# A change to a kernel

A Trainium2 kernel in Tile for eight cores. Each change is traced through the code before it is run; then its result is given, and at the end why.

## The inputs

From the reference program:

~~~python
kernel_name = 'mk_seq_postln_d1_jaxref_r4_1978d0'
~~~

The reference program's inputs, by name, type and shape, before any split over the cores:

~~~text
L0_attn_x: bfloat16 [4, 1024, 256]
L0_attn_Wq: bfloat16 [256, 256]
L0_attn_Wk: bfloat16 [256, 256]
L0_attn_Wv: bfloat16 [256, 256]
L0_attn_Wfc: bfloat16 [256, 256]
L0_ffn_router_weight: bfloat16 [32, 256]
L0_ffn_router_bias: bfloat16 [32]
L0_ffn_gate_w: bfloat16 [32, 128, 256]
L0_ffn_up_w: bfloat16 [32, 128, 256]
L0_ffn_down_w: bfloat16 [32, 256, 128]
L0_ffn_shared_gate_w: bfloat16 [256, 256]
L0_ffn_shared_up_w: bfloat16 [256, 256]
L0_ffn_shared_down_w: bfloat16 [256, 256]
~~~

## The kernel

This version passes the check below. Parts that the changes do not touch are left out, as marked.

~~~python
import concourse.bass as bass
from concourse import mybir
from concourse.masks import make_identity
BF = mybir.dt.bfloat16
F32 = mybir.dt.float32
F16 = mybir.dt.float16
I32 = mybir.dt.int32
AF = mybir.ActivationFunctionType
OP = mybir.AluOpType
AX = mybir.AxisListType
def input_shard_spec():
    return {"L0_attn_x": (("core_a", "core_b"), "hbm", None)}
def layernorm(nc, sm, h, out, mag, tag, nb=4):
    st = sm.tile([128, nb, 6], F32, name="st" + tag)
    mv = sm.tile([128, nb, 2], F32, name="mv" + tag)
    for j in range(nb):
        nc.vector.bn_stats(out=st[:, j, :], in_=h(j))
    for j in range(nb):
        nc.vector.bn_aggr(out=mv[:, j, :], in_=st[:, j, :])
    ve = sm.tile([128, nb], F32, name="ve" + tag)
    nc.vector.tensor_scalar(out=ve[:], in0=mv[:, :, 1], scalar1=1e-5, scalar2=None, op0=OP.add)
    rs = sm.tile([128, nb], F32, name="rs" + tag)
    nc.gpsimd.tensor_tensor(out=rs[:], in0=ve[:], in1=mag[:, 0:nb], op=OP.pow)
    nm = sm.tile([128, nb], F32, name="nm" + tag)
# ... lines 25 to 31 left out
def kernel(tc, ins, outs):
    nc = tc.nc
    out = outs[0]
    V, A, G, PE = nc.vector, nc.scalar, nc.gpsimd, nc.tensor
# ... lines 36 to 39 left out
    with tc.sbuf_pool(name="sb", bufs=1) as sb, tc.sbuf_pool(name="sm", bufs=1) as sm, \
            tc.tile_pool(name="dr", bufs=1, space=bass.MemoryType.DRAM) as dr, tc.sbuf_pool(name="wk", bufs=3) as wk:
        abp = tc.sbuf_pool(name="ab", bufs=1)
        ab = abp.__enter__()
        xp_ = ab.tile([128, 4, 256], BF, name="xp_")
        wq = ab.tile([128, 2, 256], BF, name="wq")
        wkk = ab.tile([128, 2, 256], BF, name="wkk")
        wv = ab.tile([128, 2, 256], BF, name="wv")
        rb1 = sm.tile([128, 32], BF, name="rb1")
        A.dma_start(out=xp_[:], in_=x.rearrange("(j p) c -> p j c", p=128))
        nc.sync.dma_start(out=wq[:], in_=ins["L0_attn_Wq"][:, :].rearrange("(b p) c -> p b c", p=128))
        A.dma_start(out=wkk[:], in_=ins["L0_attn_Wk"][:, :].rearrange("(b p) c -> p b c", p=128))
        nc.sync.dma_start(out=wv[:], in_=ins["L0_attn_Wv"][:, :].rearrange("(b p) c -> p b c", p=128))
        A.dma_start(out=rb1[:], in_=ins["L0_ffn_router_bias"][:].unsqueeze(0).to_broadcast([128, 32]))
        xT = sb.tile([128, 2, 512], BF, name="xT")
        WqkT = ab.tile([128, 2, 512], BF, name="WqkT")
        WvP = ab.tile([128, 2, 16, 2, 16], BF, name="WvP")
        WfT = ab.tile([128, 2, 256], BF, name="WfT")
        WrT = sb.tile([128, 2, 32], BF, name="WrT")
        sgT = sb.tile([128, 2, 256], BF, name="sgT")
        suT = sb.tile([128, 2, 256], BF, name="suT")
        sdT = sb.tile([128, 2, 256], BF, name="sdT")
        GT = sb.tile([128, 2, 4096], BF, name="GT")
        UT = sb.tile([128, 2, 4096], BF, name="UT")
        DT = sb.tile([128, 8192], BF, name="DT")
# ... lines 65 to 76 left out
        idb = sb.tile([128, 128], BF, name="idb")
        make_identity(nc, idb[:])
        pi = sm.tile([128, 1], I32, name="pi")
        G.iota(pi[:], pattern=[[0, 1]], base=0, channel_multiplier=1)
        WfP = ab.tile([128, 2, 16, 256], BF, name="WfP")
        G.memset(WfP[:].rearrange("p a b c -> p (a b c)").bitcast(F32), 0.0)
        wz = ab.tile([128, 512], BF, name="wz")
        V.memset(wz[:], 0.0)
        mag = sm.tile([128, 4], F32, name="mag")
        V.memset(mag[:], -0.5)
        dum = sm.tile([128, 4], F32, name="dum")
        A.activation(dum[:], mag[:], AF.Exp)
        idh = sb.tile([128, 128], F16, name="idh")
        V.tensor_copy(idh[:], idb[:])
        pb = sm.tile([128, 2], I32, name="pb")
        V.tensor_single_scalar(out=pb[:, 0:1], in_=pi[:], scalar=1, op=OP.bitwise_and)
        V.tensor_single_scalar(out=pb[:, 1:2], in_=pi[:], scalar=16, op=OP.bitwise_and)
        mo = sm.tile([128, 2], F32, name="mo")
        ms = sm.tile([128, 2], F32, name="ms")
        V.tensor_copy(mo[:, 1:2], pb[:, 0:1])
        rcol = sm.tile([128, 1], F32, name="rcol")
        pr = sm.tile([128, 1], I32, name="pr")
        V.tensor_single_scalar(out=pr[:], in_=pi[:], scalar=31, op=OP.bitwise_and)
        V.tensor_scalar(out=rcol[:], in0=pr[:], scalar1=1.0, scalar2=None, op0=OP.add)
        V.tensor_scalar(out=ms[:, 1:2], in0=pb[:, 1:2], scalar1=0.0625, scalar2=None, op0=OP.mult)
        V.tensor_scalar(out=mo[:, 0:1], in0=mo[:, 1:2], scalar1=-1.0, scalar2=1.0, op0=OP.mult, op1=OP.add)
        V.tensor_scalar(out=ms[:, 0:1], in0=ms[:, 1:2], scalar1=-1.0, scalar2=1.0, op0=OP.mult, op1=OP.add)
        wfd = dr.tile([256, 256], BF, name="wfd")
        G.dma_start(out=wfd[:, :].rearrange("(k p) o -> p k o", p=128), in_=WfT[:])
# ... lines 106 to 109 left out
        ng = sm.tile([128, 32], I32, name="ng")
        G.iota(ng[:], pattern=[[1, 32]], base=0, channel_multiplier=0)
        nidx = sm.tile([128, 32], F32, name="nidx")
        G.tensor_scalar(out=nidx[:], in0=ng[:], scalar1=-1e-30, scalar2=None, op0=OP.mult)
        io32 = sm.tile([32, 32], F32, name="io32")
        G.tensor_copy(io32[:], ng[0:32, :])
        ecol = sm.tile([32, 1], F16, name="ecol")
        G.tensor_copy(ecol[:], pi[0:32, :])
        tri = sm.tile([128, 128], F16, name="tri")
        G.memset(tri[:], 1.0)
        G.affine_select(out=tri[:], in_=tri[:], pattern=[[1, 128]], compare_op=OP.is_ge, fill=0.0, base=0,
                        channel_multiplier=-1)
        onm = sm.tile([128, 128], F16, name="onm")
        G.memset(onm[:], 1.0)
        s4 = sm.tile([32, 1], F32, name="s4")
        G.tensor_scalar(out=s4[:], in0=pi[0:32, :], scalar1=3.5, scalar2=None, op0=OP.is_lt)
        adc = sm.tile([32, 1], F32, name="adc")
        G.tensor_scalar(out=adc[:], in0=pi[0:32, :], scalar1=-1.0 / 64, scalar2=None, op0=OP.mult)
        s4m = sm.tile([32, 1], F32, name="s4m")
        G.tensor_scalar(out=s4m[:], in0=pi[0:32, :], scalar1=1.0, scalar2=-1000.0, op0=OP.add, op1=OP.mult)
        G.tensor_tensor(out=s4m[:], in0=s4m[:], in1=s4[:], op=OP.mult)
        G.tensor_tensor(out=adc[:], in0=adc[:], in1=s4m[:], op=OP.add)
        adr = sm.tile([32, 32], F32, name="adr")
        G.tensor_scalar(out=adr[:], in0=ng[0:32, :], scalar1=-1.0 / 64, scalar2=None, op0=OP.mult)
        for e in range(4):
            G.memset(adr[:, e:e + 1], -e / 64 - 1000.0 * (e + 1))
        ior = sm.tile([128, 32], F16, name="ior")
        G.tensor_scalar(out=ior[:], in0=ng[:], scalar1=1.0, scalar2=None, op0=OP.add)
        on1 = sm.tile([128, 1], F16, name="on1")
        G.memset(on1[:], 1.0)
        rb = sm.tile([128, 32], F32, name="rb")
        G.tensor_scalar(out=rb[:], in0=rb1[:], scalar1=0.5, scalar2=None, op0=OP.add)
        gs = sm.tile([128, 4, 8], F32, name="gs")
        G.memset(gs[:].rearrange("p j g -> p (j g)"), -1e30)
        x1h = sb.tile([128, 4, 256], F16, name="x1h")
        x1T = sb.tile([128, 2, 512], F16, name="x1T")
        with tc.psum_pool(name="pa", bufs=1) as pa:
            def bank(shape, dt, name, b):
                return pa.tile(shape, dt, tag=name, name=name, offset=2048 * b)
# ... lines 149 to 151 left out
            ET = mybir.EngineType
            with tc.manual_schedule(engines={ET.PE, ET.DVE, ET.Activation}):
# ... lines 154 to 175 left out
                QKp = ab.tile([128, 4, 2, 16, 2, 16], F16, name="QKp")
                QKT = ab.tile([128, 4, 2, 32, 16], F16, name="QKT")
                K2 = ab.tile([128, 4, 16, 16], F16, name="K2")
                VT = ab.tile([128, 64, 2, 16], F16, name="VT")
                V2 = ab.tile([128, 64, 32], F16, name="V2")
                P = ab.tile([128, 2, 4, 8, 16], F16, name="P")
                Pn = ab.tile([128, 2, 4, 8, 16], F16, name="Pn")
                PT = ab.tile([128, 2, 4, 4, 32], F16, name="PT")
                at = ab.tile([128, 16, 4, 4, 4], F16, name="at")
                xc = xT[:].rearrange("p k (b c n) -> p k c b n", c=4, n=16)
                S = [None, None]
                rz = [None, None]
                def evac(T):
                    for o in range(2):
                        dst = QKp[:, T, :, :, o, :].rearrange("p a h d -> p (a h) d")
                        src = qk[T][:].rearrange("p (n d) -> p n d", d=16)
                        if T == 0 and o == 1:
                            V.tensor_scalar(out=dst, in0=src, scalar1=mo[:, o:o + 1], scalar2=None, op0=OP.mult)
                        else:
                            A.activation(dst, src, AF.Copy, scale=mo[:, o:o + 1])
                def turn(T):
                    V.transpose(QKT[:, T].rearrange("p a i h -> p a h i"),
                                QKp[:, T].rearrange("p a h o d -> p a h (o d)"))
                def pairs(T):
                    kv = QKT[:, T:T + 2, 1].rearrange("p T (i o) h -> p T i o h", o=2)
                    V.tensor_tensor(out=K2[:, T:T + 2], in0=kv[:, :, :, 0], in1=kv[:, :, :, 1], op=OP.add)
                def scores(hf):
                    S[hf] = bank([128, 4, 512], F32, f"S{hf}", 4 * hf)
                    for Tl in range(2):
                        T = 2 * hf + Tl
# ... lines 206 to 216 left out
                def view(hf):
                    return S[hf][:, :, 0:128].rearrange("p j (q t) -> p j q t", t=16)
                def rowmax(hf):
                    m = wk.tile([128, 4, 8], F16, tag="m", name="m")
                    V.tensor_reduce(out=m[:], in_=view(hf), axis=AX.X, op=OP.max, negate=True)
                    for j in range(4):
                        PE.matmul(S[hf][:, j, 0:128], lhsT=idh[:], rhs=m[:, j].unsqueeze(2).to_broadcast([128, 8, 16]),
                                  start=False, stop=True, skip_group_check=True)
                def rowsum(hf):
                    z = wk.tile([128, 4, 8], F32, tag="z", name="z")
                    V.tensor_reduce(out=z[:], in_=P[:, hf], axis=AX.X, op=OP.add)
                    rz[hf] = wk.tile([128, 4, 8], F32, tag="rz", name="rz")
                    V.reciprocal(rz[hf][:], z[:])
                def norm(hf):
                    V.tensor_tensor(out=Pn[:, hf], in0=P[:, hf],
                                    in1=rz[hf][:].unsqueeze(3).to_broadcast([128, 4, 8, 16]), op=OP.mult)
                    V.transpose(PT[:, hf], Pn[:, hf].rearrange("p j (q s) t -> p j q (s t)", s=2))
                def turn_v(hf):
                    V.transpose(V2[:].rearrange("p (b T) n -> p b T n", T=4)[:, :, 2 * hf:2 * hf + 2],
                                VT[:].rearrange("p (b T) s t -> p b T (s t)", T=4)[:, :, 2 * hf:2 * hf + 2])
                def attend(hf):
                    O = bank([128, 4, 512], F32, f"O{hf}", 4 * hf)
                    for Tl in range(2):
                        T = 2 * hf + Tl
# ... lines 241 to 252 left out
                def keep(hf, O):
                    for Tl in range(2):
                        A.copy(at[:, :, :, :, 2 * hf + Tl].rearrange("p h c n -> p c n h"),
                               O[:, :, 64 * Tl:64 * Tl + 64].rearrange("p c (n h) -> p c n h", h=16))
# ... lines 257 to 265 left out
                for t in range(16):
                    for k in range(2):
                        for c in range(4):
                            PE.matmul(vv[t // 4][32 * c:32 * c + 32, t % 4, :],
                                      lhsT=WvP[:, k, t].rearrange("p o d -> p (o d)"), rhs=xc[:, k, c], start=(k == 0),
                                      stop=(k == 1), tile_position=(0, 32 * c), skip_group_check=True)
                    if t % 4 == 3:
                        src = vv[t // 4][:].rearrange("p t (j s n) -> p t j s n", s=2, n=16)
                        dst = VT[:].rearrange("p (j n) s t -> p t j s n", n=16)
                        for s2 in range(2):
                            A.activation(dst[:, t - 3:t + 1, :, s2], src[:, :, :, s2], AF.Copy,
                                         scale=ms[:, s2:s2 + 1])
                evac(2)
                scores(0)
                rowmax(0)
                A.activation(P[:, 0], view(0), AF.Exp, scale=0.25)
                evac(3)
                turn_v(0)
# ... lines 284 to 292 left out
                rowmax(1)
                A.activation(P[:, 1], view(1), AF.Exp, scale=0.25)
                A.activation(dum[:], P[:, 1, 0, 0, 0:4], AF.Silu)
                rowsum(1)
                norm(1)
                F = [bank([128, 256], F32, f"F{j}", j) for j in range(4)]
                for j in range(4):
                    for k in range(2):
                        PE.matmul(F[j][:, 128 * k:128 * k + 128], lhsT=xT[:, k, 128 * j:128 * j + 128], rhs=idb[:],
                                  start=(k == 0), stop=False, skip_group_check=True)
                O1 = attend(1)
                keep(1, O1)
                av = at[:].rearrange("p h c n T -> p h (c n T)")
                for h in range(16):
                    for s2 in range(2):
                        for j in range(4):
                            pj = slice(32 * j, 32 * j + 32)
                            PE.matmul(F[j][64 * s2:64 * s2 + 64, :], lhsT=av[pj, h, :], rhs=WfP[pj, s2, h, :],
                                      start=False, stop=(h == 15), tile_position=(32 * j, 64 * s2),
                                      skip_group_check=True)
                wn = bank([128, 512], F32, "wn", 5)
                for _ in range(14):
                    PE.matmul(wn[:], lhsT=xT[:, 0, 0:128], rhs=xT[:, 0, :], start=True, stop=True)
            layernorm(nc, sm, lambda j: F[j][:], x1h, mag, "a")
            abp.__exit__(None, None, None)
            mop = tc.sbuf_pool(name="mo", bufs=1, reuse_waits="tile")
            mo_ = mop.__enter__()
            NS, NF = 11, 3
            hdc = mo_.tile([128, 2, 4, 128], F16, name="hdc")
            G.memset(hdc[:].rearrange("p t s r -> p (t s r)").bitcast(F32), 0.0)
            GTv = GT[:].rearrange("p k (e i) -> p k e i", i=128)
            UTv = UT[:].rearrange("p k (e i) -> p k e i", i=128)
            DTv = DT[:].rearrange("p (e h) -> p e h", h=256)
            y = [bank([128, 2, 256], F32, f"y{h}", 4 + h) for h in range(2)]
            def gate_up(n, gl, ul):
                g = bank([128, 512], F32, f"g{n}", 2 + n % 2)
                u = bank([128, 512], F32, f"u{n}", 6 + n % 2)
                for k in range(2):
                    PE.matmul(g[:], lhsT=gl(k), rhs=x1T[:, k], start=(k == 0), stop=(k == 1))
                for k in range(2):
                    PE.matmul(u[:], lhsT=ul(k), rhs=x1T[:, k], start=(k == 0), stop=(k == 1))
                return g, u
            def static(n, gl, ul, name):
                g, u = gate_up(n, gl, ul)
                sl = wk.tile([128, 512], F16, tag="sl", name="sl")
                A.activation(sl[:], g[:], AF.Silu)
                uc = wk.tile([128, 512], F16, tag="uc", name="uc")
                A.copy(uc[:], u[:])
                hd = sm.tile([128, 512], F16, name=name)
                G.tensor_tensor(out=hd[:], in0=sl[:], in1=uc[:], op=OP.mult)
                return hd
            def shared(n):
                cs = slice(128 * n, 128 * n + 128)
                return static(n, lambda k: sgT[:, k, cs], lambda k: suT[:, k, cs], f"hs{n}")
            def first(n):
                return static(2 + n, lambda k: GTv[:, k, n, :], lambda k: UTv[:, k, n, :], f"hf{n}")
            def down(hw, rhs, halves=(0, 1), last=False):
                for h in halves:
                    for j in range(2):
                        c0 = 128 * (2 * h + j if len(halves) == 2 else j)
                        PE.matmul(y[h][:, j, :], lhsT=hw[:, c0:c0 + 128], rhs=rhs, start=False, stop=last,
                                  skip_group_check=True)
            def numbers(t, a, n):
                _, evs = nc.values_load_multi_w_load_instructions(
                    t[0:1, bass.ds(a, n)], engines=(ET.PE,), min_val=0, max_val=31,
                    skip_runtime_bounds_check_because="the list holds expert numbers")
                return [bass.ds(ev, 1) for ev in evs]
            def dense(n, e, d=""):
                g, u = gate_up(n, lambda k: GTv[:, k, e, :], lambda k: UTv[:, k, e, :])
                sl = wk.tile([128, 512], F16, tag="sl" + d, name="sl")
                A.activation(sl[:], g[:], AF.Silu)
                hd = wk.tile([128, 512], F16, tag="hd" + d, name="hd")
                V.tensor_tensor(out=hd[:], in0=sl[:], in1=u[:], op=OP.mult)
                return hd
            def weigh(hd, i, src, d=""):
                if src is None:
                    b = i % 2 if isinstance(i, int) else 0
                    wb = bank([128, 512], F32, f"wbd{i if isinstance(i, int) else 'i'}", b)
                    PE.matmul(wb[:], lhsT=ohm[:, bass.ds(i, 1)].to_broadcast([32, 128]), rhs=wT[:], start=True, stop=True)
                    src = wb[:]
                hw = wk.tile([128, 512], F16, tag="hw" + d, name="hw")
                V.tensor_tensor(out=hw[:], in0=hd[:], in1=src, op=OP.mult)
                return hw
            with tc.manual_schedule(engines={ET.PE, ET.DVE, ET.Activation}):
                xp = [bank([128, 512], F16, f"xp{k}", 6 + k) for k in range(2)]
                for k in range(2):
                    for j in range(4):
                        PE.transpose(xp[k][:, 128 * j:128 * j + 128], x1h[:, j, 128 * k:128 * k + 128], idh[:])
                V.tensor_copy(x1T[:, 0], xp[0][:])
                A.copy(x1T[:, 1], xp[1][:])
                L = bank([128, 4, 32], F32, "L", 0)
                for k in range(2):
                    for j in range(4):
                        PE.matmul(L[:, j, :], lhsT=x1T[:, k, 128 * j:128 * j + 128], rhs=WrT[:, k, :],
                                  start=(k == 0 and j == 0), stop=(k == 1), skip_group_check=True)
                th = sm.tile([128, 4, 32], F32, name="th")
                A.activation(th[:], L[:], AF.Tanh, scale=0.5)
                for h in range(2):
                    for j in range(2):
                        PE.matmul(y[h][:, j, :], lhsT=idh[:], rhs=x1h[:, 2 * h + j, :], start=(j == 0), stop=False,
                                  skip_group_check=True)
                hs = [shared(0), shared(1)]
                hf = [first(0), first(1)]
                down(hs[0], sdT[:, 0, :])
                sf = sm.tile([128, 4, 4, 8], F32, name="sf")
                sff = sf[:].rearrange("p j g e -> p j (g e)")
                V.scalar_tensor_tensor(out=sff, in0=th[:], scalar=0.5,
                                       in1=rb[:].unsqueeze(1).to_broadcast([128, 4, 32]), op0=OP.mult, op1=OP.add)
                g8 = sm.tile([128, 4, 4, 8], F32, name="g8")
                for j in range(4):
# ... lines 403 to 405 left out
                gt = sm.tile([128, 4, 8], F32, name="gt")
                for j in range(4):
                    V.max(out=gt[:, j, :], in_=gs[:, j, :])
                gm = sm.tile([128, 4, 4], F32, name="gm")
                V.tensor_tensor(out=gm[:], in0=gs[:, :, 0:4], in1=gt[:, :, 1:2].to_broadcast([128, 4, 4]), op=OP.is_ge)
                tm = sm.tile([128, 4, 4, 8], F32, name="tm")
                tmf = tm[:].rearrange("p j g e -> p j (g e)")
                V.tensor_tensor(out=tm[:], in0=sf[:], in1=gm[:].unsqueeze(3).to_broadcast([128, 4, 4, 8]), op=OP.mult)
                V.tensor_tensor(out=tmf, in0=tmf, in1=nidx[:].unsqueeze(1).to_broadcast([128, 4, 32]), op=OP.add)
                m8 = sm.tile([128, 4, 8], F32, name="m8")
                for j in range(4):
                    V.max(out=m8[:, j, :], in_=tmf[:, j, :])
                sel = sm.tile([128, 4, 32], F16, name="sel")
                V.tensor_tensor(out=sel[:], in0=tmf, in1=m8[:, :, 3:4].to_broadcast([128, 4, 32]), op=OP.is_ge)
                cl = bank([32, 128], F32, "cl", 1)
                for j in range(4):
# ... lines 422 to 426 left out
                sg = sm.tile([128, 4, 32], F32, name="sg")
                G.tensor_scalar(out=sg[:], in0=th[:], scalar1=0.5, scalar2=0.5, op0=OP.mult, op1=OP.add)
                w = sm.tile([128, 4, 32], F32, name="w")
                V.tensor_tensor(out=w[:], in0=sel[:], in1=sg[:], op=OP.mult)
                hf.append(first(2))
                krow = sm.tile([32, 32], F32, name="krow")
                V.tensor_tensor(out=krow[:], in0=cl[:, 0:32], in1=adr[:], op=OP.add)
                kcol = sm.tile([32, 1], F32, name="kcol")
                V.tensor_tensor(out=kcol[:], in0=cl[:, 32:33], in1=adc[:], op=OP.add)
                ws = sm.tile([128, 4], F32, name="ws")
                V.tensor_reduce(out=ws[:], in_=w[:], axis=AX.X, op=OP.add)
                pos = sm.tile([32, 1], F32, name="pos")
                jk = sm.tile([32, 3, 32], F32, name="jk")
# ... lines 440 to 442 left out
                ohp = sm.tile([32, 32], F16, name="ohp")
# ... lines 444 to 446 left out
                lst = sm.tile([1, 32], I32, name="lst")
                V.tensor_copy(lst[:], cl[0:1, 64:96])
                w16 = sm.tile([128, 4, 32], F16, name="w16")
# ... lines 450 to 458 left out
                wT = sb.tile([32, 512], F16, name="wT")
                A.copy(wT[:], wp[:])
                nd = sm.tile([32, 1], F32, name="nd")
                V.tensor_scalar(out=jk[:, 1], in0=krow[:], scalar1=32.4, scalar2=None, op0=OP.is_gt, op1=OP.add,
                                accum_out=nd[:])
                nn = sm.tile([32, 1], F32, name="nn")
                V.tensor_scalar(out=jk[:, 2], in0=krow[:], scalar1=0.4, scalar2=None, op0=OP.is_gt, op1=OP.add,
                                accum_out=nn[:])
                act = sm.tile([32, 1], F32, name="act")
                V.tensor_scalar(out=act[:], in0=kcol[:], scalar1=0.4, scalar2=None, op0=OP.is_gt)
                dd = sm.tile([32, 1], F32, name="dd")
                V.scalar_tensor_tensor(out=dd[:], in0=nn[:], scalar=-8.0, in1=nd[:], op0=OP.add, op1=OP.max)
                isd = sm.tile([32, 1], F32, name="isd")
                V.scalar_tensor_tensor(out=isd[:], in0=pos[:], scalar=dd[:, 0:1], in1=s4[:], op0=OP.is_lt, op1=OP.max)
                posc = sm.tile([32, 1], F32, name="posc")
                V.tensor_tensor(out=posc[:], in0=pos[:], in1=dd[:], op=OP.subtract)
                ohm = sm.tile([32, 32], F16, name="ohm")
                V.tensor_scalar(out=ohm[:], in0=io32[:], scalar1=pos[:, 0:1], scalar2=isd[:, 0:1], op0=OP.is_equal,
                                op1=OP.mult)
                rs = sm.tile([128, 4, 32], F16, name="rs")
                V.tensor_tensor(out=rs[:], in0=rk[:], in1=sel[:], op=OP.mult)
                ohc = sm.tile([32, 8], F16, name="ohc")
                V.tensor_scalar(out=ohc[:], in0=io32[:, 0:8], scalar1=posc[:, 0:1], scalar2=act[:, 0:1], op0=OP.is_equal,
                                op1=OP.mult)
                di = sm.tile([1, 1], I32, name="di")
                V.tensor_copy(di[:], dd[0:1, :])
                ohr = sm.tile([32, 8, 32], F16, name="ohr")
                G.tensor_copy(ohr[:], ohc[:].unsqueeze(2).to_broadcast([32, 8, 32]))
                hf3 = gate_up(5, lambda k: GTv[:, k, 3, :], lambda k: UTv[:, k, 3, :])
                sl3 = wk.tile([128, 512], F16, tag="sl", name="sl")
                A.activation(sl3[:], hf3[0][:], AF.Silu)
                wl = bank([32, 512], F32, "wl", 1)
                PE.matmul(wl[:], lhsT=ohm[:], rhs=wT[:], start=True, stop=True)
                wls = sb.tile([32, 512], F16, name="wls")
                A.copy(wls[:], wl[:])
                wld = dr.tile([32, 512], F16, name="wld")
                nc.sync.dma_start(out=wld[:, :], in_=wls[:])
                wbs = mo_.tile([128, NS + 4, 512], F16, name="wbs")
                for a, b, t in ((0, 2, 0), (2, 4, 2), (4, 6, 4), (28, 30, NS), (30, 32, NS + 2), (6, NS, 6)):
                    nc.sync.dma_start(out=wbs[:, t:t + b - a, :],
                                      in_=wld[a:b, :].unsqueeze(0).to_broadcast([128, b - a, 512]))
                rp = bank([32, 512], F16, "rp", 0)
                for j in range(4):
                    PE.transpose(rp[:, 128 * j:128 * j + 128], rs[:, j, :], idh[:])
                rT = sm.tile([32, 512], F16, name="rT")
                A.copy(rT[:], rp[:])
                uc3 = wk.tile([128, 512], F16, tag="uc", name="uc")
                A.copy(uc3[:], hf3[1][:])
                hf.append(sm.tile([128, 512], F16, name="hf3"))
                G.tensor_tensor(out=hf[3][:], in0=sl3[:], in1=uc3[:], op=OP.mult)
                ev = numbers(lst, 0, NS)
                D, hw, fw = [None] * NS, [None] * NS, [None] * 4
                WS = [mo_.tile([128, 512], F16, name=f"WS{t}") for t in range(2)]
                lh = [ohr[:, 4 * t:4 * t + 4].rearrange("p s r -> p (s r)") for t in range(2)]
                wbf = [mo_.tile([128, 512], F16, name=f"wbf{t}") for t in range(2)]
                def dense_gu(i):
                    D[i] = list(gate_up(6 + i, lambda k: GTv[:, k, ev[i], :], lambda k: UTv[:, k, ev[i], :]))
                    sl = wk.tile([128, 512], F16, tag="sl", name="sl")
                    A.activation(sl[:], D[i][0][:], AF.Silu)
                    D[i].append(sl)
                def dense_hd(i):
                    hd = mo_.tile([128, 512], F16, name=f"hd{i}")
                    V.tensor_tensor(out=hd[:], in0=D[i][2][:], in1=D[i][1][:], op=OP.mult)
                    D[i] = hd
                def dense_hw(i):
                    hw[i] = mo_.tile([128, 512], F16, name=f"hw{i}")
                    V.tensor_tensor(out=hw[i][:], in0=D[i][:], in1=wbs[:, i, :], op=OP.mult)
                def dense_down(i):
                    down(hw[i], DTv[:, ev[i], :])
                def weigh_static(n, eng):
                    fw[n] = sm.tile([128, 512], F16, name=f"fw{n}")
                    eng.tensor_tensor(out=fw[n][:], in0=hf[n][:], in1=wbs[:, NS + n, :], op=OP.mult)
                def map_weights(t):
                    wbc = bank([128, 512], F32, f"wbc{t}", 1)
                    PE.matmul(wbc[:], lhsT=lh[t], rhs=wT[:], start=True, stop=True)
                    A.copy(wbf[t][:], wbc[:])
                def map_ranks(t):
                    rbc = bank([128, 512], F32, f"rbc{t}", 1)
                    PE.matmul(rbc[:], lhsT=lh[t], rhs=rT[:], start=True, stop=True)
                    V.scalar_tensor_tensor(out=WS[t][:], in0=rbc[:], scalar=rcol[:, 0:1], in1=wbf[t][:],
                                           op0=OP.is_equal, op1=OP.mult)
                dense_gu(0)
                lc = bank([128, 64], F32, "lc", 0)
                PE.matmul(lc[0:1, 32:40], lhsT=ecol[:], rhs=ohc[:], start=True, stop=True, skip_group_check=True)
                for j in range(4):
                    PE.matmul(lc[:, 8 * j:8 * j + 8], lhsT=rT[:, 128 * j:128 * j + 128], rhs=ohc[:], start=(j == 0),
                              stop=True, skip_group_check=True)
                lsc = sm.tile([1, 8], I32, name="lsc")
                V.tensor_copy(lsc[:], lc[0:1, 32:40])
                Gc = mo_.tile([128, 4, 8, 32], F16, name="Gc")
                V.tensor_tensor(out=Gc[:].rearrange("p j s r -> p (j s) r"),
                                in0=lc[:, 0:32].unsqueeze(2).to_broadcast([128, 32, 32]),
                                in1=ior[:].unsqueeze(1).to_broadcast([128, 32, 32]), op=OP.is_equal)
                map_weights(0)
                dense_hd(0)
                dense_gu(1)
                dense_hd(1)
                xg = bank([128, 2, 256], F32, "xg", 0)
                for k in range(2):
                    for j in range(4):
                        PE.matmul(xg[:, k, :], lhsT=x1h[:, j, 128 * k:128 * k + 128],
                                  rhs=Gc[:, j].rearrange("p s r -> p (s r)"), start=(j == 0), stop=(j == 3),
                                  skip_group_check=True)
                xgT = mo_.tile([128, 2, 256], F16, name="xgT")
                A.copy(xgT[:], xg[:])
                down(hs[1], sdT[:, 1, :])
                dense_gu(2)
                dense_hd(2)
                map_weights(1)
                ec = numbers(lsc, 0, 8)
                dense_hw(0)
                gu = bank([128, 2, 256], F32, "gu", 0)
                def segments(a, b):
                    for s in range(a, b):
                        for z, W in enumerate((GTv, UTv)):
                            for k in range(2):
                                PE.matmul(gu[:, z, 32 * s:32 * s + 32], lhsT=W[:, k, ec[s], :],
                                          rhs=xgT[:, k, 32 * s:32 * s + 32], start=(k == 0), stop=(k == 1),
                                          skip_group_check=True)
                segments(0, 4)
                dense_down(0)
                segments(4, 8)
                dense_hw(1)
                slc = mo_.tile([128, 256], F16, name="slc")
                A.activation(slc[:], gu[:, 0, :], AF.Silu)
                for t in range(2):
                    for s in range(4):
                        c = slice(128 * t + 32 * s, 128 * t + 32 * s + 32)
                        V.tensor_tensor(out=hdc[:, t, s, 32 * s:32 * s + 32], in0=slc[:, c], in1=gu[:, 1, c], op=OP.mult)
                dense_hw(2)
                map_ranks(0)
                dense_down(1)
                map_ranks(1)
                for n in range(4):
                    weigh_static(n, V if n % 2 else G)
                dense_down(2)
                eo = bank([128, 2, 256], F32, "eo", 1)
                for t in range(2):
                    for s in range(4):
                        PE.matmul(eo[:, t, :], lhsT=hdc[:, t, s, :], rhs=DTv[:, ec[4 * t + s], :], start=(s == 0),
                                  stop=(s == 3), skip_group_check=True)
                eoh = mo_.tile([128, 2, 256], F16, name="eoh")
                A.copy(eoh[:], eo[:])
            def fill(h, last=False):
                for n in range(4):
                    down(fw[n][:, 256 * h:256 * h + 256], DTv[:, n, :], halves=(h,))
                for t in range(2):
                    down(WS[t][:, 256 * h:256 * h + 256], eoh[:, t, :], halves=(h,))
            tc.no_sync_barrier()
            cnt = nc.values_load(di[0:1, 0:1], min_val=0, max_val=28)
            with tc.If(cnt > NS):
                es = numbers(lst, NS, 2)
                hd = [dense(NS + 1 + z, es[z], "a") for z in range(2)]
                for z in range(2):
                    down(weigh(hd[z], NS + z, None, "a"), DTv[:, es[z], :])
            with tc.If(cnt > NS + 2):
                with tc.For_i(NS + 2, cnt, 1) as i:
                    e, = numbers(lst, i, 1)
                    down(weigh(dense(0, e, "b"), i, None, "b"), DTv[:, e, :])
            of = out[:, :, :].rearrange("a b c -> (a b) c").rearrange("(r j p) c -> j p r c", p=128, j=4)
            pieces = [(0, 2), (2, 1), (3, 1)]
            ob = [mo_.tile([128, n, 256], BF, name=f"ob{j}") for j, n in pieces]
            every = [mo_.tile([128, 8, n * 256], BF, name=f"every{j}") for j, n in pieces]
            st = sm.tile([128, 4, 6], F32, name="stb")
            mv = sm.tile([128, 4, 2], F32, name="mvb")
            ve = sm.tile([128, 4], F32, name="veb")
            rv = sm.tile([128, 4], F32, name="rvb")
            nm = sm.tile([128, 4], F32, name="nmb")
            def moments(j0, n):
                for j in range(j0, j0 + n):
                    V.bn_stats(out=st[:, j, :], in_=y[j // 2][:, j % 2, :])
                for j in range(j0, j0 + n):
                    V.bn_aggr(out=mv[:, j, :], in_=st[:, j, :])
                V.tensor_scalar(out=ve[:, j0:j0 + n], in0=mv[:, j0:j0 + n, 1], scalar1=1e-5, scalar2=None, op0=OP.add)
                G.tensor_tensor(out=rv[:, j0:j0 + n], in0=ve[:, j0:j0 + n], in1=mag[:, 0:n], op=OP.pow)
            with tc.collective(replica_groups=[list(range(8))], shared_outs=[e[:] for e in every], sems=3) as cc, \
                    tc.manual_schedule(engines={ET.PE, ET.DVE, ET.Activation}):
                def send(i):
                    j0, n = pieces[i]
                    cc.remote_dma_broadcast_einops(every[i][:], ob[i][:].rearrange("p j c -> p (j c)"),
                                                   remote_sem=cc.sems[i], repeat="R p f -> S p R f")
                    cc.wait_inc(cc.sems[i], 16, acquire=[every[i][:]])
                    ew = every[i][:].rearrange("p r (j c) -> p j r c", j=n)
                    for j in range(n):
                        eng = nc.scalar if j0 + j == 3 else nc.sync
                        eng.dma_start(out=of[j0 + j], in_=ew[:, j])
                def pair_down(p, js=(0, 1)):
                    h, i, hw_ = p
                    for j in js:
                        for z in range(2):
                            PE.matmul(y[h][:, j, :], lhsT=hw_[:, z, 128 * j:128 * j + 128], rhs=DTv[:, ev[i + z], :],
                                      start=False, stop=True, skip_group_check=True)
                prev = None
                NP = (NS - NF) // 2
                for h in range(2):
                    hs_ = slice(256 * h, 256 * h + 256)
                    for q in range(NP):
                        i = NF + 2 * q
                        g = bank([128, 2, 256], F32, f"gh{h}{q}", 2 + q % 2)
                        u = bank([128, 2, 256], F32, f"uh{h}{q}", 6 + q % 2)
                        for dst, W in ((g, GTv), (u, UTv)):
                            for z in range(2):
                                for k in range(2):
                                    PE.matmul(dst[:, z, :], lhsT=W[:, k, ev[i + z], :], rhs=x1T[:, k, hs_],
                                              start=(k == 0), stop=(k == 1), skip_group_check=True)
                        sl = wk.tile([128, 2, 256], F16, tag="sl", name="sl")
                        A.activation(sl[:], g[:], AF.Silu)
                        hd = wk.tile([128, 2, 256], F16, tag="hd", name="hd")
                        V.tensor_tensor(out=hd[:], in0=sl[:], in1=u[:], op=OP.mult)
                        hw_ = wk.tile([128, 2, 256], F16, tag="hw", name="hw")
                        V.tensor_tensor(out=hw_[:], in0=hd[:], in1=wbs[:, i:i + 2, hs_], op=OP.mult)
                        if q == (0 if h == 0 else NP - 1):
                            fill(h)
                        if prev is not None:
                            pair_down(prev)
                        prev = h, i, hw_
                        if h == 1 and q == 0:
                            moments(0, 2)
                        if h == 1 and q == 1:
                            V.scalar_tensor_tensor(out=nm[:, 0:2], in0=mv[:, 0:2, 0], scalar=-1.0, in1=rv[:, 0:2],
                                                   op0=OP.mult, op1=OP.mult)
                            for j in range(2):
                                A.activation(ob[0][:, j, :], y[0][:, j, :], AF.Identity, bias=nm[:, j:j + 1],
                                             scale=rv[:, j:j + 1])
                            send(0)
                for j in range(2):
                    pair_down(prev, (j,))
                    moments(2 + j, 1)
                for j in range(2):
                    V.tensor_scalar(out=ob[1 + j][:, 0, :], in0=y[1][:, j, :], scalar1=mv[:, 2 + j, 0:1],
                                    scalar2=rv[:, 2 + j:3 + j], op0=OP.subtract, op1=OP.mult)
                    send(1 + j)
        mop.__exit__(None, None, None)
~~~

## The check

Each version is built for the chip and then run in the instruction-level simulator with its race detector on. The run must end, and the outputs must be finite and agree with the reference within bounds. A version can fail by a data race, a semaphore race, a deadlock, NaN or inf, wrong values, a read of memory that it has not written, or a refusal by the build. The simulator fills memory that was never written with NaN and refuses most reads of bytes that still belong to an earlier tile. Tile gives a tile its slot at its first write; tiles of one tag take their slots in the order in which the code first writes them, while other ready work may be reordered; a deadlock over slots is found when the kernel is built.

## Change 1, to the kernel above

~~~diff
--- before.py
+++ after.py
@@ -318,8 +318,8 @@
             mop = tc.sbuf_pool(name="mo", bufs=1, reuse_waits="tile")
             mo_ = mop.__enter__()
             NS, NF = 11, 3
-            hdc = mo_.tile([128, 2, 4, 128], F16, name="hdc")
-            G.memset(hdc[:].rearrange("p t s r -> p (t s r)").bitcast(F32), 0.0)
+            hdc = mo_.tile([128, 2, 640], F16, name="hdc")
+            G.memset(hdc[:].rearrange("p t s -> p (t s)").bitcast(F32), 0.0)
             GTv = GT[:].rearrange("p k (e i) -> p k e i", i=128)
             UTv = UT[:].rearrange("p k (e i) -> p k e i", i=128)
             DTv = DT[:].rearrange("p (e h) -> p e h", h=256)
@@ -366,7 +366,7 @@
                 return hd
             def weigh(hd, i, src, d=""):
                 if src is None:
-                    b = i % 2 if isinstance(i, int) else 0
+                    b = 1
                     wb = bank([128, 512], F32, f"wbd{i if isinstance(i, int) else 'i'}", b)
                     PE.matmul(wb[:], lhsT=ohm[:, bass.ds(i, 1)].to_broadcast([32, 128]), rhs=wT[:], start=True, stop=True)
                     src = wb[:]
@@ -549,61 +549,7 @@
                 V.tensor_tensor(out=Gc[:].rearrange("p j s r -> p (j s) r"),
                                 in0=lc[:, 0:32].unsqueeze(2).to_broadcast([128, 32, 32]),
                                 in1=ior[:].unsqueeze(1).to_broadcast([128, 32, 32]), op=OP.is_equal)
-                map_weights(0)
                 dense_hd(0)
-                dense_gu(1)
-                dense_hd(1)
-                xg = bank([128, 2, 256], F32, "xg", 0)
-                for k in range(2):
-                    for j in range(4):
-                        PE.matmul(xg[:, k, :], lhsT=x1h[:, j, 128 * k:128 * k + 128],
-                                  rhs=Gc[:, j].rearrange("p s r -> p (s r)"), start=(j == 0), stop=(j == 3),
-                                  skip_group_check=True)
-                xgT = mo_.tile([128, 2, 256], F16, name="xgT")
-                A.copy(xgT[:], xg[:])
-                down(hs[1], sdT[:, 1, :])
-                dense_gu(2)
-                dense_hd(2)
-                map_weights(1)
-                ec = numbers(lsc, 0, 8)
-                dense_hw(0)
-                gu = bank([128, 2, 256], F32, "gu", 0)
-                def segments(a, b):
-                    for s in range(a, b):
-                        for z, W in enumerate((GTv, UTv)):
-                            for k in range(2):
-                                PE.matmul(gu[:, z, 32 * s:32 * s + 32], lhsT=W[:, k, ec[s], :],
-                                          rhs=xgT[:, k, 32 * s:32 * s + 32], start=(k == 0), stop=(k == 1),
-                                          skip_group_check=True)
-                segments(0, 4)
-                dense_down(0)
-                segments(4, 8)
-                dense_hw(1)
-                slc = mo_.tile([128, 256], F16, name="slc")
-                A.activation(slc[:], gu[:, 0, :], AF.Silu)
-                for t in range(2):
-                    for s in range(4):
-                        c = slice(128 * t + 32 * s, 128 * t + 32 * s + 32)
-                        V.tensor_tensor(out=hdc[:, t, s, 32 * s:32 * s + 32], in0=slc[:, c], in1=gu[:, 1, c], op=OP.mult)
-                dense_hw(2)
-                map_ranks(0)
-                dense_down(1)
-                map_ranks(1)
-                for n in range(4):
-                    weigh_static(n, V if n % 2 else G)
-                dense_down(2)
-                eo = bank([128, 2, 256], F32, "eo", 1)
-                for t in range(2):
-                    for s in range(4):
-                        PE.matmul(eo[:, t, :], lhsT=hdc[:, t, s, :], rhs=DTv[:, ec[4 * t + s], :], start=(s == 0),
-                                  stop=(s == 3), skip_group_check=True)
-                eoh = mo_.tile([128, 2, 256], F16, name="eoh")
-                A.copy(eoh[:], eo[:])
-            def fill(h, last=False):
-                for n in range(4):
-                    down(fw[n][:, 256 * h:256 * h + 256], DTv[:, n, :], halves=(h,))
-                for t in range(2):
-                    down(WS[t][:, 256 * h:256 * h + 256], eoh[:, t, :], halves=(h,))
             tc.no_sync_barrier()
             cnt = nc.values_load(di[0:1, 0:1], min_val=0, max_val=28)
             with tc.If(cnt > NS):
@@ -631,6 +577,11 @@
                     V.bn_aggr(out=mv[:, j, :], in_=st[:, j, :])
                 V.tensor_scalar(out=ve[:, j0:j0 + n], in0=mv[:, j0:j0 + n, 1], scalar1=1e-5, scalar2=None, op0=OP.add)
                 G.tensor_tensor(out=rv[:, j0:j0 + n], in0=ve[:, j0:j0 + n], in1=mag[:, 0:n], op=OP.pow)
+            def fill(h, ns, ts):
+                for n in ns:
+                    down(fw[n][:, 256 * h:256 * h + 256], DTv[:, n, :], halves=(h,))
+                for t in ts:
+                    down(WS[t][:, 256 * h:256 * h + 256], eoh[:, t, :], halves=(h,))
             with tc.collective(replica_groups=[list(range(8))], shared_outs=[e[:] for e in every], sems=3) as cc, \
                     tc.manual_schedule(engines={ET.PE, ET.DVE, ET.Activation}):
                 def send(i):
@@ -642,47 +593,113 @@
                     for j in range(n):
                         eng = nc.scalar if j0 + j == 3 else nc.sync
                         eng.dma_start(out=of[j0 + j], in_=ew[:, j])
-                def pair_down(p, js=(0, 1)):
-                    h, i, hw_ = p
+                NP = (NS - NF) // 2
+                pu, ph = {}, {}
+                def pair_gu(h, q):
+                    i, hs_ = NF + 2 * q, slice(256 * h, 256 * h + 256)
+                    g = bank([128, 2, 256], F32, f"gh{h}{q}", 2 + (q + 1) % 2)
+                    u = bank([128, 2, 256], F32, f"uh{h}{q}", 6 + (q + 1) % 2)
+                    for dst, W in ((g, GTv), (u, UTv)):
+                        for z in range(2):
+                            for k in range(2):
+                                PE.matmul(dst[:, z, :], lhsT=W[:, k, ev[i + z], :], rhs=x1T[:, k, hs_],
+                                          start=(k == 0), stop=(k == 1), skip_group_check=True)
+                    sl = wk.tile([128, 2, 256], F16, tag="sl", name="sl")
+                    A.activation(sl[:], g[:], AF.Silu)
+                    pu[h, q] = u, sl
+                def pair_hw(h, q):
+                    i, hs_ = NF + 2 * q, slice(256 * h, 256 * h + 256)
+                    u, sl = pu[h, q]
+                    hd = wk.tile([128, 2, 256], F16, tag="hd", name="hd")
+                    V.tensor_tensor(out=hd[:], in0=sl[:], in1=u[:], op=OP.mult)
+                    ph[h, q] = wk.tile([128, 2, 256], F16, tag="hw", name="hw")
+                    V.tensor_tensor(out=ph[h, q][:], in0=hd[:], in1=wbs[:, i:i + 2, hs_], op=OP.mult)
+                def pair_down(h, q, js=(0, 1)):
                     for j in js:
                         for z in range(2):
-                            PE.matmul(y[h][:, j, :], lhsT=hw_[:, z, 128 * j:128 * j + 128], rhs=DTv[:, ev[i + z], :],
-                                      start=False, stop=True, skip_group_check=True)
-                prev = None
-                NP = (NS - NF) // 2
-                for h in range(2):
-                    hs_ = slice(256 * h, 256 * h + 256)
-                    for q in range(NP):
-                        i = NF + 2 * q
-                        g = bank([128, 2, 256], F32, f"gh{h}{q}", 2 + q % 2)
-                        u = bank([128, 2, 256], F32, f"uh{h}{q}", 6 + q % 2)
-                        for dst, W in ((g, GTv), (u, UTv)):
-                            for z in range(2):
-                                for k in range(2):
-                                    PE.matmul(dst[:, z, :], lhsT=W[:, k, ev[i + z], :], rhs=x1T[:, k, hs_],
-                                              start=(k == 0), stop=(k == 1), skip_group_check=True)
-                        sl = wk.tile([128, 2, 256], F16, tag="sl", name="sl")
-                        A.activation(sl[:], g[:], AF.Silu)
-                        hd = wk.tile([128, 2, 256], F16, tag="hd", name="hd")
-                        V.tensor_tensor(out=hd[:], in0=sl[:], in1=u[:], op=OP.mult)
-                        hw_ = wk.tile([128, 2, 256], F16, tag="hw", name="hw")
-                        V.tensor_tensor(out=hw_[:], in0=hd[:], in1=wbs[:, i:i + 2, hs_], op=OP.mult)
-                        if q == (0 if h == 0 else NP - 1):
-                            fill(h)
-                        if prev is not None:
-                            pair_down(prev)
-                        prev = h, i, hw_
-                        if h == 1 and q == 0:
-                            moments(0, 2)
-                        if h == 1 and q == 1:
-                            V.scalar_tensor_tensor(out=nm[:, 0:2], in0=mv[:, 0:2, 0], scalar=-1.0, in1=rv[:, 0:2],
-                                                   op0=OP.mult, op1=OP.mult)
-                            for j in range(2):
-                                A.activation(ob[0][:, j, :], y[0][:, j, :], AF.Identity, bias=nm[:, j:j + 1],
-                                             scale=rv[:, j:j + 1])
-                            send(0)
+                            PE.matmul(y[h][:, j, :], lhsT=ph[h, q][:, z, 128 * j:128 * j + 128],
+                                      rhs=DTv[:, ev[NF + 2 * q + z], :], start=False, stop=True, skip_group_check=True)
+                map_weights(0)
+                dense_gu(1)
+                dense_hd(1)
+                dense_gu(2)
+                dense_hd(2)
+                dense_hw(0)
+                dense_hw(1)
+                xg = bank([128, 2, 256], F32, "xg", 0)
+                for k in range(2):
+                    for j in range(4):
+                        PE.matmul(xg[:, k, :], lhsT=x1h[:, j, 128 * k:128 * k + 128],
+                                  rhs=Gc[:, j].rearrange("p s r -> p (s r)"), start=(j == 0), stop=(j == 3),
+                                  skip_group_check=True)
+                xgT = mo_.tile([128, 2, 256], F16, name="xgT")
+                A.copy(xgT[:], xg[:])
+                down(hs[1], sdT[:, 1, :])
+                map_weights(1)
+                ec = numbers(lsc, 0, 8)
+                pair_gu(0, 0)
+                gu = bank([128, 2, 256], F32, "gu", 0)
+                def segments(a, b):
+                    for s in range(a, b):
+                        for z, W in enumerate((GTv, UTv)):
+                            for k in range(2):
+                                PE.matmul(gu[:, z, 32 * s:32 * s + 32], lhsT=W[:, k, ec[s], :],
+                                          rhs=xgT[:, k, 32 * s:32 * s + 32], start=(k == 0), stop=(k == 1),
+                                          skip_group_check=True)
+                segments(0, 4)
+                dense_down(0)
+                segments(4, 8)
+                slc = mo_.tile([128, 2, 4, 32], F16, name="slc")
+                guv = gu[:].rearrange("p z (t s r) -> p z t s r", t=2, s=4)
+                A.activation(slc[:], guv[:, 0], AF.Silu)
+                dense_hw(2)
+                pair_hw(0, 0)
+                dense_down(1)
+                pair_gu(0, 1)
+                map_ranks(0)
+                V.tensor_tensor(out=hdc[:].rearrange("p t (s q) -> p t s q", q=160)[:, :, :, 0:32], in0=slc[:],
+                                in1=guv[:, 1], op=OP.mult)
+                pair_hw(0, 1)
+                dense_down(2)
+                map_ranks(1)
+                for n in range(4):
+                    weigh_static(n, V if n % 2 else G)
+                pair_down(0, 0)
+                pair_gu(0, 2)
+                pair_hw(0, 2)
+                eo = bank([128, 2, 256], F32, "eo", 1)
+                for t in range(2):
+                    for s in range(4):
+                        PE.matmul(eo[:, t, :], lhsT=hdc[:, t, 128 * s:128 * s + 128], rhs=DTv[:, ec[4 * t + s], :],
+                                  start=(s == 0), stop=(s == 3), skip_group_check=True)
+                eoh = mo_.tile([128, 2, 256], F16, name="eoh")
+                A.copy(eoh[:], eo[:])
+                pair_down(0, 1)
+                pair_gu(0, 3)
+                pair_hw(0, 3)
+                pair_down(0, 2)
+                fill(0, range(4), range(2))
+                pair_gu(1, 0)
+                pair_hw(1, 0)
+                pair_down(0, 3)
+                moments(0, 2)
+                pair_gu(1, 1)
+                pair_hw(1, 1)
+                pair_down(1, 0)
+                V.scalar_tensor_tensor(out=nm[:, 0:2], in0=mv[:, 0:2, 0], scalar=-1.0, in1=rv[:, 0:2], op0=OP.mult,
+                                       op1=OP.mult)
                 for j in range(2):
-                    pair_down(prev, (j,))
+                    A.activation(ob[0][:, j, :], y[0][:, j, :], AF.Identity, bias=nm[:, j:j + 1], scale=rv[:, j:j + 1])
+                send(0)
+                pair_gu(1, 2)
+                pair_hw(1, 2)
+                pair_down(1, 1)
+                pair_gu(1, 3)
+                pair_hw(1, 3)
+                pair_down(1, 2)
+                fill(1, range(4), range(2))
+                for j in range(2):
+                    pair_down(1, 3, (j,))
                     moments(2 + j, 1)
                 for j in range(2):
                     V.tensor_scalar(out=ob[1 + j][:, 0, :], in0=y[1][:, j, :], scalar1=mv[:, 2 + j, 0:1],
~~~

### Trace

**Step 1. The hunks in order.**
- `hdc` goes from `[128, 2, 4, 128]` to `[128, 2, 640]` F16; its memset view follows.
- `weigh`: `wb` always sits in bank 1 instead of bank `i % 2` or 0.
- The first manual block now ends after `dense_hd(0)`. The rest (map, dense 1 and 2, segments, `eo`, `weigh_static`) and `fill` are taken out.
- `fill(h, ns, ts)` is defined after `moments`.
- In the collective block the pair loop becomes `pair_gu`, `pair_hw`, `pair_down`. The moved work is interleaved by hand: banks 0, 1, 2, 3, 6, 7, tags `sl`, `hd`, `hw`; `slc` becomes `[128, 2, 4, 32]`, and the eight small `hdc` writes become one.

**Step 2. Does the strided `hdc` view put each block where the matmul expects it?** The write is `rearrange("p t (s q) -> p t s q", q=160)[:, :, :, 0:32]`, 4 × 160 = 640. It hits columns 0–31, 160–191, 320–351 and 480–511 in each t. The read is `hdc[:, t, 128 * s:128 * s + 128]`. For s=0 the block is at offset 0, for s=1 at 160−128=32, for s=2 at 320−256=64, for s=3 at 480−384=96. That is the old `32 * s` placement. No read window holds a second block: 128–255 holds only 160–191, and 384–511 only 480–511. The rest is zero from the memset, which covers 1280 F16 or 640 F32. Values and coverage agree.

**Step 3. Operands of the merged multiply.** `guv` splits 256 into t=2, s=4, r=32, the same column 128t+32s+r as the old `c`. `A.activation(slc[:], guv[:, 0], ...)` fills all of `slc`. The `V.tensor_tensor` takes `slc` from SBUF and `guv[:, 1]` from PSUM: one PSUM input, which the Trainium skill's PSUM page allows. The output goes to SBUF in F16. Shapes are all [128, 2, 4, 32], and the output's t step 640 equals 4 × 160, so the pattern is at most three free dims. Legal.

**Step 4. Do the conditional blocks, now earlier, meet live PSUM?** Before `tc.If` the live banks are `lc` (0), `wl` (1, read by `A.copy(wls...)`), g6 and u6 (2 and 6), g5 and u5 (3 and 7), and `y` (4, 5). `dense_hd(0)` reads u6 and the silu of g6 before the barrier; `lsc` and `Gc` read `lc` before it too. Inside, `dense(12)` takes 2 and 6, `dense(13)` 3 and 7, and `wb` bank 1. With z=0 and z=1 both in bank 1, the second `wb` matmul must follow the first `V.tensor_tensor(out=hw...)`, which the code writes earlier in `weigh`. The loop body has one `wb` and one g/u pair. Nothing in bank 1 is needed across the blocks: `wbc0` is made afterwards.

The `ohm` and `wT` that `weigh` reads are made before the barrier. `y` already holds the `start=(j == 0)` matmuls, so `start=False` adds correctly. Addition order changes only rounding.

**Step 5. Names across the conditional.** `hd` becomes a list there, but `dense_hd` uses its own local `hd` and stores `D[i]`. `hw` inside `weigh` is local, so the list `hw` survives. `hs`, `hf`, `fw`, `ev`, `lh`, `WS` and `wbf` are not rebound. `e`, `i`, `st` and `nm` are rebound, but the moved functions take `i` as a parameter. `fill` reads `eoh` and `fw` when called, after both are set. Every name resolves.

**Step 6. Banks 2, 3, 6, 7 after the conditional.** `dense_gu(1)` is g7/u7 in 3 and 7; `dense_gu(2)` is 2 and 6. `pair_gu(0,0)` uses `2 + (0+1)%2` = 3 and 7, after `dense_hd(1)`. `pair_gu(0,1)` uses 2 and 6, after `dense_hd(2)`. `pair_gu(0,2)` returns to 3 and 7 after `pair_hw(0,0)`; `pair_gu(0,3)` to 2 and 6 after `pair_hw(0,1)`. `pair_gu(1,0)` follows `pair_hw(0,2)`, and `pair_gu(1,3)`, the last, follows `pair_hw(1,1)`. Each earlier reader stands before the next writer in code, so Tile's waits point backward only.

**Step 7. Banks 0 and 1.** Bank 0 runs `lc`, `xg`, `gu`. `xg` is copied to `xgT` before `gu` begins. Bank 1 runs `wbc0`, `wbc1`, `rbc0`, `rbc1`, `eo`. `wbc0` is copied by ACT before `map_weights(1)`; `rbc0` and `rbc1` are read by DVE in their own calls; `eo` comes after `map_ranks(1)`. In `xg`, `gu` and `eo` each accumulation group closes before the next `start` in that bank, so a `first_mm` clearing bits over the whole bank loses no open sum. Clean.

**Step 8. Can a tag of three slots block the manual order?** `hw`: written by pair (0,0), (0,1), (0,2), then a fourth time by (0,3). That needs `pair_down(0,0)`, which stands before `pair_hw(0,2)`. A middle trip, (1,1), needs the slot of (0,2), whose `pair_down(0,2)` stands before `fill(0, ...)`. The last, (1,3), needs (1,0), whose down precedes `send(0)`. `sl`: at most two are live, D[1] or D[2] then the pairs, each freed in its `dense_hd` or `pair_hw`. `hd` is consumed at once. No wait points forward, so there is no cycle.

**Step 9. Is every term in `y` before its statistics?** y[0] receives `x1h` from the `start=(j == 0)` matmuls, `hs[0]`, `hs[1]`, dense 0, 1, 2, the `down` of the conditional blocks, `fill(0, range(4), range(2))`, and pair downs (0,0) to (0,3). The last stands directly before `moments(0, 2)`. y[1] receives the same `x1h`, `hs`, dense and conditional terms, `pair_down(1, 0)` to `(1, 2)`, `fill(1, ...)`, then `pair_down(1, 3, (j,))` before `moments(2 + j, 1)`. The pairs cover i = 3, 5, 7, 9 with z, so experts 3–10 once each; dense covers 0–2. Nothing is dropped or doubled.

One question: `moments(3, 1)` reads bank 5 after PE has written column half 1, and `moments(2, 1)` reads bank 5 before that write. Tile orders same-bank pairs of engines, and PE comes second in code. The order is closed.

**Step 10. Data produced for moved reads.** `wbs[:, i]` covers 0–10 and `NS + n` covers 11–14, all written by the six DMAs; slices 6–10 were already read after the conditional. `dense_hw(2)` precedes `dense_down(2)`. `weigh_static` for n=0..3 precedes `fill(0)`, and `WS[t]` is written by `map_ranks` after `wbf[t]`. `ec` reads `lsc`, written before the barrier. Eleven `ev` and eight `ec` values were live together before as well.

**Step 11. The collective.** `every` is written only by peers and read only in `send`, after `cc.wait_inc(cc.sems[i], 16, ...)`. The moved tiles are separate names of `mo_`, so incoming writes cannot hit them. `send(0)`, `send(1)` and `send(2)` each use their own semaphore once. The added engine work lies before `send(0)`. A register load, `ec = numbers(lsc, 0, 8)`, now stands inside the collective; the Trainium skill does not say anything against it, and the load touches only local SBUF and PE.

**Step 12. Space.** `hdc` grows 512 bytes per partition; `slc` keeps its size. Growth is small.

**Step 13. Weighing.** No fault was followed to a failure. The riskiest new access is PE's read of the overlapping-stride `hdc` windows, closed by `q=160` against `128 * s` plus the memset. What remains is the builder's treatment of the load inside the collective and of tiles carried across the conditionals. The forecast is a pass.

Verdict before the run: it passes the check (chance of passing: 84 in 100).

### Result

The version passed the check.

## Why change 1 passed

A near version deadlocked:

~~~text
concourse.bass_interp.DeadlockException: Deadlock detected!
Tile u12_1481 (needed by I-1474, BassTileConditionalBlock from kernel.py::544) is waiting for a slot of tag 'u12' (without tag= or offset=, a tile's tag is its name) of pool 'pa' (bufs=1); live tiles on the bytes of that tag's free slots: u6_1443.
If tiles on the same bytes must be live at the same time, give one of them other bytes, for example with offset= or a larger ring window.
Core 0, ins I-1516, BassTileConditionalBlock from kernel.py::549 deadlocked waiting for instruction I-1509, InstMatmult from kernel.py::371 to start in instruction I-1516
[cut]
~~~

From that version to this one (the hunks that bear on the fault; one other is left out):

~~~diff
--- before.py
+++ after.py
@@ -539,5 +539,16 @@
                                            op0=OP.is_equal, op1=OP.mult)
                 dense_gu(0)
-                dense_gu(1)
+                lc = bank([128, 64], F32, "lc", 0)
+                PE.matmul(lc[0:1, 32:40], lhsT=ecol[:], rhs=ohc[:], start=True, stop=True, skip_group_check=True)
+                for j in range(4):
+                    PE.matmul(lc[:, 8 * j:8 * j + 8], lhsT=rT[:, 128 * j:128 * j + 128], rhs=ohc[:], start=(j == 0),
+                              stop=True, skip_group_check=True)
+                lsc = sm.tile([1, 8], I32, name="lsc")
+                V.tensor_copy(lsc[:], lc[0:1, 32:40])
+                Gc = mo_.tile([128, 4, 8, 32], F16, name="Gc")
+                V.tensor_tensor(out=Gc[:].rearrange("p j s r -> p (j s) r"),
+                                in0=lc[:, 0:32].unsqueeze(2).to_broadcast([128, 32, 32]),
+                                in1=ior[:].unsqueeze(1).to_broadcast([128, 32, 32]), op=OP.is_equal)
+                dense_hd(0)
             tc.no_sync_barrier()
             cnt = nc.values_load(di[0:1, 0:1], min_val=0, max_val=28)
@@ -609,18 +620,7 @@
                             PE.matmul(y[h][:, j, :], lhsT=ph[h, q][:, z, 128 * j:128 * j + 128],
                                       rhs=DTv[:, ev[NF + 2 * q + z], :], start=False, stop=True, skip_group_check=True)
-                lc = bank([128, 64], F32, "lc", 0)
-                PE.matmul(lc[0:1, 32:40], lhsT=ecol[:], rhs=ohc[:], start=True, stop=True, skip_group_check=True)
-                for j in range(4):
-                    PE.matmul(lc[:, 8 * j:8 * j + 8], lhsT=rT[:, 128 * j:128 * j + 128], rhs=ohc[:], start=(j == 0),
-                              stop=True, skip_group_check=True)
-                lsc = sm.tile([1, 8], I32, name="lsc")
-                V.tensor_copy(lsc[:], lc[0:1, 32:40])
-                Gc = mo_.tile([128, 4, 8, 32], F16, name="Gc")
-                V.tensor_tensor(out=Gc[:].rearrange("p j s r -> p (j s) r"),
-                                in0=lc[:, 0:32].unsqueeze(2).to_broadcast([128, 32, 32]),
-                                in1=ior[:].unsqueeze(1).to_broadcast([128, 32, 32]), op=OP.is_equal)
-                dense_hd(0)
+                map_weights(0)
+                dense_gu(1)
                 dense_hd(1)
-                map_weights(0)
                 dense_gu(2)
                 dense_hd(2)
~~~

The easiest place to break was PSUM bank 6 across the conditional blocks. `gate_up` puts `u` at `6 + n % 2`: `dense_gu(0)` makes `u6` and, inside the first `tc.If`, `dense(NS + 1 + z, ...)` makes `u12`, both in bank 6.

The near version traced `dense_gu(0)` and `dense_gu(1)` before the blocks and left `dense_hd(0)`, the reader of `u6`, after them. The message names the pair: `u12_1481`, needed by a `BassTileConditionalBlock`, waits for a slot while the live tile is `u6_1443`. The block needs bank 6, and the reader that frees it stands behind the block.

The rule comes from the message, together with the language's statement that everything inside an `If` is scheduled as one unit. A tile written before a block and read after it must not lie on bytes that the block needs for a tile of its own, unless the reader can be scheduled ahead of the block.

Here `dense_hd(0)` stands before `tc.no_sync_barrier()`, so `u6` is freed first, and `dense_gu(1)` moves behind the blocks. Had `u7` stayed live with its reader held behind the block, `u13` in bank 7 would likely have met the same wait; the message does not name that pair. `lc` in bank 0 and its readers now also finish before the blocks. The kernel before the change was protected because `dense_hd(2)` and all other readers of the tiles written before the blocks in banks 2, 3, 6 and 7 came before the blocks.

On a chip. No chip run of this version is shown, and a pass in the simulator leaves that open.

The trace in hindsight. The forecast was right. Step 4 decided it: "`dense_hd(0)` reads u6 and the silu of g6 before the barrier". It did not state that the block is one unit, so that a later reader held behind it would deadlock.

Step 1: "The first manual block": it is the second; the attention part already stands in a `tc.manual_schedule` block.

Step 5: "`e`, `i`, `st` and `nm` are rebound": in the printed kernel body after the change `i`, `st` and `nm` are bound once; the others of those names are local to `layernorm` or to the nested functions.

Step 11: "written only by peers": the count of 16 is 8 senders times 2, so the core's own broadcast is among them. "The moved tiles are separate names of `mo_`" is also too wide: `fw` comes from `sm`, the `sl` tiles from `wk` and the banks from `pa`.

Step 13: "overlapping-stride": the windows 0–127, 128–255, 256–383 and 384–511 do not overlap.

The pass settles, for the simulator, the doubts left in step 13 about the load inside the collective and the tiles carried across the blocks.

To carry over. When conditional blocks move into the middle of a hand-ordered schedule, list the PSUM tiles written before and read after them, and check that no block makes a tile of its own in one of their banks.
